# A change to a kernel

A Trainium2 kernel in raw Bass. Each change is traced through the code before it is run; then its result is given, and at the end why.

## The inputs

From the reference program:

~~~python
kernel_name = 'mk_recurrent_d1_jaxref_r4_0fa64e'
~~~

The reference program's inputs, by name, type and shape:

~~~text
L0_attn_x: float32 [8, 512, 256]
L0_attn_Wq: float32 [256, 256]
L0_attn_Wk: float32 [256, 256]
L0_attn_Wv: float32 [256, 256]
L0_attn_Wo: float32 [256, 256]
L0_attn_Wf: float32 [16, 256]
L0_attn_delta: float32 [16]
L0_attn_norm_weight: float32 [256]
L0_ffn_gate_w: float32 [8, 256]
L0_ffn_w_gate: float32 [8, 1024, 256]
L0_ffn_w_up: float32 [8, 1024, 256]
L0_ffn_w_down: float32 [8, 256, 1024]
~~~

## The kernel

This version passes the check below. Parts that the changes do not touch are left out, as marked.

~~~python
from contextlib import ExitStack
import numpy as np
import concourse.bass as bass
from concourse import mybir
ALU = mybir.AluOpType
ACT = mybir.ActivationFunctionType
AX = mybir.AxisListType
F32 = mybir.dt.float32
F32R = mybir.dt.float32r
I32 = mybir.dt.int32
U32 = mybir.dt.uint32
P = 128
B, N, D = 8, 512, 256
H, HD = 16, 16
E, I = 8, 1024
CAP = N // E * 2
TPB = N // P
NT = B * TPB
KD = D // P
NL = E + H
NLP = 32
HH = H // KD
G4 = 4
NG = H // G4
PAIR = 2 * HD
NPAIR = H // 2
MI = I // P
BW = 2 * KD * P + D
HALF = 2
HI, LO = 0, 1
PASSES = [(HI, HI), (HI, LO), (LO, HI)]
LN_EPS, RMS_EPS = 1e-5, 1e-6
TOPK_ROUND = 8
# ... lines 34 to 37 left out
def build(nc, x, w_attn, w_logit, delta, norm_w, w_experts, out):
# ... lines 39 to 45 left out
    with ExitStack() as whole:
        def sb_in(stack):
            return lambda name, shape, dt=F32: stack.enter_context(nc.sbuf_tensor(name, shape, dt))
        def ps_in(stack):
            return lambda name, shape: stack.enter_context(nc.psum_tensor(name, shape, F32))
        def sems_in(stack):
            def make(*names):
                made = [stack.enter_context(nc.semaphore(n)) for n in names]
                return made if len(made) > 1 else made[0]
            return make
        def pair_in(stack):
            make = sems_in(stack)
# ... lines 58 to 61 left out
        ident = sb("ident", [P, P])
# ... lines 63 to 75 left out
        xg, small, y_sb = sb("xg", [P, TPB, D]), sb("small", [P, TPB * D]), sb("y_sb", [P, TPB, D])
# ... lines 77 to 91 left out
        tri, ones, after = (consts[:, n * P:(n + 1) * P] for n in range(1, 4))
# ... lines 93 to 113 left out
def normalise(nc, stage, x_tiles, xn_tiles, w_attn, w_logit, delta, norm_w, ident, tri, ones, after, delta_row,
              logits, x_all, xn_stored, stat, w_in, attn_w, attn_raw, norm_col, arena, fixed):
    stack, sb, ps, sem, pair = stage
# ... lines 117 to 121 left out
    with stack:
# ... lines 123 to 140 left out
        with nc.Block() as block:
# ... lines 142 to 154 left out
            def _(pool):
# ... lines 156 to 177 left out
                def finish_root(p):
                    r = PARTS[p]
                    pool.wait_ge(root, p + 1)
                    for k in range(2):
                        at = 10 * p + 4 * k
# ... lines 183 to 209 left out
            def _(act):
# ... lines 211 to 228 left out
                def scaled(half):
                    act.wait_ge(nw, 10)
                    for t in range(2 * half, 2 * half + 2):
                        ins = act.activation(x_all[:, t, :], x_all[:, t, :], ACT.Identity,
                                             scale=rstd[:, t:t + 1], bias=shift[:, t:t + 1])
                    ins.then_inc(xn_done, 1)
# ... lines 235 to 265 left out
            def _(dve):
# ... lines 267 to 305 left out
                def scale_logits(half):
                    t = slice(half * NT // 2, (half + 1) * NT // 2)
                    dve.wait_ge(l_turned, (half + 1) * B // 2)
# ... lines 309 to 313 left out
                dve.tensor_tensor(xt0[:, LO, :, :], t_ps[i % 2][:, :, :], f32(xt0[:, HI, :, :]), ALU.subtract).then_inc(kept_lo, 1)
# ... lines 315 to 317 left out
            def _(pe):
                pe.wait_ge(consts, 7)
                def turn(i):
# ... lines 321 to 327 left out
                    for k in range(KD):
                        for t in range(TPB):
                            tile = b % B * TPB + t
                            mm = pe.transpose(t_ps[s][:, k, t * P:(t + 1) * P], x_all[:, tile, k * P:(k + 1) * P], ident[:, :])
                    mm.then_inc(t_done[s], 1)
                def project(b):
# ... lines 334 to 338 left out
                    for k in range(KD):
                        for t in range(TPB):
                            mm = pe.matmul(l_ps[s][t * NLP:(t + 1) * NLP, 0:P], wc[:, k, :],
                                           raw_t[b % HELD][:, k, t * P:(t + 1) * P],
                                           start=(k == 0), stop=(k == KD - 1), skip_group_check=True)
                    mm.then_inc(l_done[s], 1)
                def turn_back(b):
                    pe.wait_ge(l_read[b % 2], b // 2 + 1)
                    pe.transpose(lt_ps[:, b * TPB:(b + 1) * TPB, :].rearrange("p t n -> p (t n)"), l_sb[b % 2][:, :],
                                 ident[:, :]).then_inc(l_turned, 1)
                pe.wait_ge(wl_in, 16)
                for k in range(KD):
                    mm = pe.matmul(l_ps[1][:, P:P + NLP], ones[:, :], wl[:, k, :], start=(k == 0), stop=(k == KD - 1))
                mm.then_inc(summed, 1)
# ... lines 353 to 359 left out
def top_step(dve, topk, n, aff_t, top_val, top_at):
    r, step = n // 3, n % 3
    at = slice(r * TOPK_ROUND, (r + 1) * TOPK_ROUND)
    if n:
        dve.wait_ge(topk, n)
    if step == 0:
        dve.max(top_val[:, at], aff_t[:, :]).then_inc(topk, 1)
    elif step == 1:
        dve.max_index(top_at[:, at], top_val[:, at], aff_t[:, :]).then_inc(topk, 1)
    else:
        dve.match_replace(aff_t[:, :], top_val[:, at], aff_t[:, :], -1.0).then_inc(topk, 1)
def mixed(nc, stage, x, out, xn_dram, qk_dram, lb_tiles, s_dram, ffn_dram, w_experts, d_out, ident, tri, ones,
          after, delta_row, logits, qs0, qs1, e_row, xg, small, y_sb, x_all, xn_stored, stat,
          attn_in, attn_raw, norm_col, dec_more, dec_last, ahead, aff_t, top_val, top_at, top_idx, top_rev, batch_base, neg_lb, exp_rest, exp_tot,
          attn_w, wo_r, w_r, hid_r, xgt, topk, arena, fixed):
    stack, sb, ps, sem, pair = stage
# ... lines 376 to 378 left out
    K_PART, Q_PART = (HI, HI, LO), (HI, LO, HI)
    LOADS = 3 + 3 * 2
    SB = TPB * NG
# ... lines 382 to 388 stand in the diff
    GATE, UP, DOWN = 0, KD * P, 2 * KD * P
    ROUNDS = CAP // TOPK_ROUND
    TOP_STEPS = 3 * ROUNDS - 1
    MASKED = -1e30
# ... lines 393 to 408 stand in the diff
        if u % SB not in PLACES[place]:
            return None
        kind, later, m = PLACES[place][u % SB]
        b = u // SB + later
        return (kind, b, m) if 0 <= b < B else None
    order = {job: n for n, job in enumerate(FIRST)}
    for u in range(LAST):
        for where in PLACES:
            if job_of(where, u):
                order[job_of(where, u)] = len(order)
# ... lines 419 to 426 left out
    with stack:
# ... lines 428 to 471 left out
        up_ps = [ps(f"up_ps{s}", [P, 512]) for s in range(2)]
# ... lines 473 to 494 left out
        def a_of(t):
            return a_more if t < FREE and t % 2 else a_ps[:, :, :]
        def free_at(job):
            n = order[job]
            if n < len(FIRST):
                return max(0, n - 2)
            return n if bank_of(job) is m_ps else 0
        m_done, m_read, merge = sem("m_done"), sem("m_read"), sem("merge")
        soft, aff_exp, aff_turned = sem("soft"), sem("aff_exp"), sem("aff_turned")
        chain, a_step, lb_summed, rest_summed = pair("chain"), pair("a_step"), sem("lb_summed"), sem("rest_summed")
        tot_set, lb_turned, t_hi = sem("tot_set"), sem("lb_turned"), sem("t_hi")
        xn_done, shift_done, v_hi, v_lo = [sem(f"xn_done{b}") for b in range(B)], sem("shift_done"), sem("v_hi"), sem("v_lo")
        wo_scaled, wo_hi, wo_lo = sem("wo_scaled"), sem("wo_hi"), sem("wo_lo")
        xt_in, row_in, masked = pair("xt_in"), sem("row_in"), sem("masked")
        lb_in = [sem(f"lb_in{n}") for n in range(4)]
        st_in, qk_out, qk_th, qk_hi, lo_done = pair("st_in"), pair("qk_out"), sem("qk_th"), sem("qk_hi"), sem("lo_done")
        e_done, a_done, a_read, av_done = sem("e_done"), sem("a_done"), sem("a_read"), sem("av_done")
        row_exp, qs_done, inter_done = sem("row_exp"), sem("qs_done"), sem("inter_done")
        s_step, o_sq, o_hi, o_lo = sem("s_step"), sem("o_sq"), sem("o_hi"), sem("o_lo")
# ... lines 514 to 519 stand in the diff
                                                      sem("hl_done"), sem("dn_done"))
        r_step, x_in, s_in = sem("r_step"), sem("x_in"), sem("s_in")
        f_in, g2_done, c_step, o_done, o_out = sem("f_in"), sem("g2_done"), sem("c_step"), sem("o_done"), sem("o_out")
# ... lines 523 to 529 stand in the diff
            @block.sync
            def _(sp):
                def store_xn(b):
                    sp.wait_ge(xn_done[b], 1)
# ... lines 534 to 536 left out
                def load_x(b):
                    sp.wait_ge(xn_stored[b], 16)
                    sp.wait_ge(m_done, order["v", b - 2, 1] + 1)
                    for k in range(KD):
# ... lines 541 to 551 stand in the diff
                                         .broadcast_to([HH, HD, P])).then_inc(row_in, 16)
                def load_lb(n):
                    if n >= 4:
                        sp.wait_ge(e_done, 2 * n - (2 if n >= 6 else 6))
                    sp.dma_start(lb_of(n), lb_tiles[n // 2, n % 2 * HH:(n % 2 + 1) * HH, :].unsqueeze(0)
                                 .broadcast_to([P, HH, P])).then_inc(lb_here(n)[0], 16)
                def load_weights(n):
                    if n >= 2:
                        sp.wait_ge(w_lo, n - 1)
                    sp.dma_start(w_raw[n % 2][:, :], w_experts[n // MI, n % MI, :, :]).then_inc(w_in[n % 2], 16)
                def store_part(b, i):
                    n = 4 * b + i
                    sp.wait_ge(lo_done, n + 1)
                    if i == 0 and b >= 2:
                        sp.wait_ge(st_in[1], 16 * LOADS * 2 * (b - 1))
                    which, m = (K, i) if i < 2 else (Q, i - 2)
                    sp.dma_start(qk_dram[b % 2, which, :, m * P:(m + 1) * P, :].rearrange("l p n -> p l n"),
                                 f32(qk_r[n % 2][:, :, :])).then_inc(qk_out[n % 2], 16)
# ... lines 570 to 574 left out
                def load_stacks(ch):
# ... lines 576 to 584 left out
                    for g in range(3):
                        rows = qk_dram[b % 2, Q, Q_PART[g], :, cols].rearrange("(r p) n -> p r n", p=PAIR)
                        for h in range(2):
                            at = PAIR * g + HD * h
                            sp.dma_start(f32(q_st[s][at:at + HD, :, h, :]), rows[h * HD:(h + 1) * HD, :, :])\
                              .then_inc(st_in[s], 16)
                def store_s(ch):
                    sp.wait_ge(m_read, order["y", ch // TPB, ch % TPB] + 1)
# ... lines 593 to 608 left out
                def store_lb(p):
                    sp.wait_ge(lb_turned, 2 * p + 2)
                    sp.dma_start(lb_tiles.rearrange("(g t) h n -> (t h) g n", g=TPB)[:, GROUPS[p], :], lbt[p])\
                      .then_inc(d_out, 16)
                zero_rows = ffn_dram.rearrange("(p n) d -> p (n d)", p=P)
                for n in range(2):
                    load_weights(n)
                store_part(0, 0)
                store_lb(0)
                store_part(0, 1)
                sp.wait_ge(d_out, 16)
                sp.wait_ge(chain[0], CHAIN)
                for n in range(4):
                    load_lb(n)
                store_part(0, 2)
# ... lines 624 to 637 stand in the diff
                        store_xn(XN_STORES[u])
                    if u == AHEAD + 1:
                        sp.wait_ge(zero_set, 1)
                    if AHEAD + 1 <= u < AHEAD + 1 + B // 2:
# ... lines 642 to 652 stand in the diff
                        for n in range(B // 2):
                            fetch_s(n)
                    if 10 <= at <= 13 and b + 1 < B:
                        store_part(b + 1, at - 10)
                    if u % NG == 0 and u >= NG and u // NG + 1 < NT and (u // NG + 1) % TPB:
                        load_stacks(u // NG + 1)
                    if at == SB - 2 and b + 1 < B:
# ... lines 660 to 662 left out
                    if u == TS:
# ... lines 664 to 667 left out
                        sp.wait_ge(e_done, TS)
                        sp.wait_ge(m_done, order["x", E - 1, 3] + 1)
# ... lines 670 to 674 left out
                    if u == TS + 3:
                        fetch_s(B - 1)
                        sp.wait_ge(scattered, 16 * TPB * (2 * E - 1))
# ... lines 678 to 685 stand in the diff
                for n in range(F_EARLY, B):
                    sp.wait_ge(last_out[n - F_EARLY], 16)
                    fetch_f(n)
# ... lines 689 to 692 left out
            def _(pool):
# ... lines 694 to 697 left out
                def low(n):
                    pool.wait_ge(w_hi, n + 1)
                    pool.tensor_tensor(w_r[:, n % MI, LO, :], w_raw[n % 2][:, :], f32(w_r[:, n % MI, HI, :]),
                                       ALU.subtract).then_inc(w_lo, 1)
                def gather(e, half):
                    pool.wait_ge(topk, TOP_STEPS + 2)
                    if e == 0:
                        for b in range(half * TPB, (half + 1) * TPB):
                            pool.wait_ge(xn_stored[b], 16)
                    if half == 1:
                        pool.wait_ge(m_done, order["x", e, 1] + 1)
                    elif e >= 1:
                        pool.wait_ge(m_done, order["x", e - 1, 3] + 1)
                    for t in range(TPB):
                        b = half * TPB + t
# ... lines 713 to 719 stand in the diff
                    if n == 0:
                        pool.wait_ge(zeroed, 16 * B)
                    for t in range(TPB):
                        b = half * TPB + t
                        pool.indirect_dma_start(
# ... lines 725 to 727 left out
                            .then_inc(last_out[t] if n == 2 * E - 1 else scattered, 16)
                def scaled(b):
                    for t in range(b * TPB, (b + 1) * TPB):
                        ins = pool.tensor_scalar(x_all[:, t, :], x_all[:, t, :], mv[:, t, 0:1], rstd[:, t:t + 1],
                                                 ALU.subtract, ALU.mult)
                    ins.then_inc(xn_done[b], 1)
# ... lines 734 to 736 left out
                def gates_sum(p):
                    pool.wait_ge(attn_in[2], 32)
                    shape = [P, PART[p].stop - PART[p].start, H]
                    pool.tensor_tensor(z[p], logits[:, PART[p], E:NL], delta_row[:, :].unsqueeze(1).broadcast_to(shape),
# ... lines 741 to 789 left out
                for n in range(FREE // 2):
                    mask(n)
                pool.wait_ge(wo_hi, 1)
                pool.tensor_tensor(wo_r[:, LO, :, :], attn_raw[:, 3, :, :], f32(wo_r[:, HI, :, :]),
                                   ALU.subtract).then_inc(wo_lo, 1)
                for u in range(LAST):
                    n = u - AHEAD
                    if u % 2 == 0 and FREE - 2 <= u < TS - 2:
# ... lines 798 to 804 left out
                    if n % MI == 1 and n > 1:
                        scatter(n // MI - 1)
                    if u % SB == SB - 1 and u // SB + 1 < E:
                        gather(u // SB + 1, 0)
                    if u % SB == (MI if u >= SB else 11) and u // SB < E:
# ... lines 810 to 816 stand in the diff
                    pool.wait_ge(last_out[t], 16)
            @block.scalar
            def _(act):
                def evacuate(job):
                    kind, b, m = job
                    n = order[job]
                    bank = bank_of(job)
                    if kind in ("k", "q"):
                        act.wait_ge(m_done, n + 1)
                        if 1 <= n < len(FIRST):
                            act.wait_ge(m_read, n)
                        act.activation(th[:, :], bank[:, :], ACT.Tanh, scale=0.5).then_inc(qk_th, 1)
                    elif kind == "v":
                        act.wait_ge(m_done, n + 1)
                        act.activation(v_pad[:, 2 * m:2 * m + 2, :, 0:3:2, :].rearrange("p c r s d -> p (c r) s d"),
                                       bank[:, :].rearrange("p (r s d) -> p r s d", s=2, d=HD), ACT.Copy)\
                           .then_inc(m_read, 1)
                    elif kind == "x":
                        half, kk = m // 2, m % 2
                        act.wait_ge(m_done, n + 1)
# ... lines 837 to 839 left out
                        if b >= 1:
                            act.wait_ge(up_done, (b - 1) * STEPS + (half + 1) * MI)
                        act.activation(xgt[:, HI, kk, half * 512:(half + 1) * 512], bank[:, :], ACT.Copy)\
                           .then_inc(x_hi, 1)
                    elif kind == "t":
                        at = slice(m * D, (m + 1) * D)
                        act.wait_ge(m_done, n + 1)
                        act.activation(xt[b % 2][:, HI, :, at], bank[:, :].rearrange("p (k n) -> p k n", k=KD), ACT.Copy)\
                           .then_inc(t_hi, 1)
                    elif kind == "y":
                        ch = b * TPB + m
                        act.wait_ge(m_done, n + 1)
                        if ch >= 2:
                            act.wait_ge(s_out[ch % 2], 16 * (ch // 2))
                        act.activation(s_sb[ch % 2], m_ps[:, 0:D], ACT.Copy).then_inc(m_read, 1)
                def split(job):
                    kind, b, m = job
                    if kind in ("k", "q"):
                        n = 4 * b + IQ[kind, m]
                        whole = k_f if kind == "k" else qs[b % 2]
                        act.wait_ge(m_read, order[job] + 1)
                        if n >= 2:
                            act.wait_ge(qk_out[n % 2], 16 * (n // 2))
                        act.activation(qk_r[n % 2][:, HI, :], whole[:, m, :], ACT.Copy).then_inc(qk_hi, 1)
                def decays(t):
# ... lines 865 to 868 left out
                    if t >= FREE:
                        act.wait_ge(av_done, (t - (FREE if t < FREE + DECS else DECS)) // NG + 1)
# ... lines 871 to 874 left out
                    ins.then_inc(e_done, 1)
# ... lines 876 to 882 left out
                def o_halves(ch):
                    act.wait_ge(av_done, ch + 1)
                    if ch >= 1:
                        act.wait_ge(m_done, order["y", (ch - 1) // TPB, (ch - 1) % TPB] + 1)
                    act.activation(sq, o_both, ACT.Square).then_inc(o_sq, 1)
                    act.activation(ot[:, HI, :, :], o_both, ACT.Copy).then_inc(o_hi, 1)
# ... lines 889 to 894 stand in the diff
                        for b in UNDER[n]:
                            act.wait_ge(xn_stored[b], 16)
                    if e >= 1:
                        act.wait_ge(dn_done, (e - 1) * STEPS + MI + m + 1)
                    act.activation(w_r[:, m, HI, :], w_raw[n % 2][:, :], ACT.Copy).then_inc(w_hi, 1)
# ... lines 900 to 922 left out
                def scaled(b):
                    if b >= 4:
                        act.wait_ge(shift_done, 2)
                    for t in range(b * TPB, (b + 1) * TPB):
                        ins = act.activation(x_all[:, t, :], x_all[:, t, :], ACT.Identity,
                                             scale=rstd[:, t:t + 1], bias=shift[:, t:t + 1])
                    ins.then_inc(xn_done[b], 1)
                def out_weights():
# ... lines 931 to 934 left out
                    act.activation(wo_r[:, HI, :, :], attn_raw[:, 3, :, :], ACT.Copy).then_inc(wo_hi, 1)
# ... lines 936 to 947 left out
                act.activation(attn_w[:, HI, 2, :, :], attn_raw[:, 2, :, :], ACT.Copy).then_inc(v_hi, 1)
# ... lines 949 to 965 left out
                for u in range(LAST):
                    n = u - AHEAD
                    first, second = job_of("gate", u), job_of("down", u)
# ... lines 969 to 975 left out
                    if u % NG == 0 and NG <= u <= TS:
                        o_halves(u // NG - 1)
                    if u < FREE - DECS:
# ... lines 979 to 987 stand in the diff
                    if 0 <= n < XS:
                        act.wait_ge(h_done, n + 1)
                        if n == 0:
                            act.wait_ge(av_done, 2)
                        if n >= 2:
                            act.wait_ge(dn_done, n - 1)
# ... lines 994 to 1000 stand in the diff
                        split(second)
                    if u == TS + 2:
                        act.wait_ge(r_step, 1)
# ... lines 1004 to 1006 left out
                for f in range(B):
# ... lines 1008 to 1011 left out
                    elif f >= 2:
# ... lines 1013 to 1015 left out
            def _(dve):
                def evacuate(job):
                    kind, b, m = job
                    n = order[job]
                    bank = bank_of(job)
                    if kind in ("k", "q"):
                        whole = k_f if kind == "k" else qs[b % 2]
                        dve.wait_ge(qk_th, 4 * b + IQ[kind, m] + 1)
                        dve.scalar_tensor_tensor(out=whole[:, m, :], in0=th[:, :], scalar=1.0, in1=bank[:, :],
# ... lines 1025 to 1030 stand in the diff
                            out=kds[m % 2].rearrange("p k (h d) -> p k h d", d=HD),
                            in0=m_ps[:, 0:D].rearrange("p (k h d) -> p k h d", k=KD, d=HD), scalar=0.5,
                            in1=spread(exp_rest[:, b * TPB + m, :].rearrange("p (k h) -> p k h", k=KD), HD),
                            op0=ALU.mult, op1=ALU.mult)\
                           .then_inc(m_read, 1)
                    elif kind == "u":
                        advance(b, m, n)
                    elif kind == "x":
                        half, kk = m // 2, m % 2
                        dst = slice(half * 512, (half + 1) * 512)
                        dve.wait_ge(x_hi, 4 * b + m + 1)
                        dve.tensor_tensor(xgt[:, LO, kk, dst], bank[:, :], f32(xgt[:, HI, kk, dst]), ALU.subtract)\
                           .then_inc(m_read, 1)
                    elif kind == "t":
                        at = slice(m * D, (m + 1) * D)
                        dve.wait_ge(t_hi, 2 * (b - 1) + m + 1)
                        dve.tensor_tensor(xt[b % 2][:, LO, :, at], bank[:, :].rearrange("p (k n) -> p k n", k=KD),
                                          f32(xt[b % 2][:, HI, :, at]), ALU.subtract).then_inc(m_read, 1)
                    elif kind == "top":
                        dve.wait_ge(m_done, n + 1)
                        dve.wait_ge(base_set, 1)
                        dve.wait_ge(chain[1], 1)
                        dve.tensor_copy(qs1[:, 0, 4 * B * E:8 * B * E], m_ps[:, 0:4 * B * E]).then_inc(m_read, 1)
                        dve.wait_ge(m_read, n + 1)
# ... lines 1055 to 1066 left out
                def advance(b, c, n):
                    pairs = block_mask[:, :, :, :].rearrange("p j s d -> p (j s d)").unsqueeze(1).broadcast_to([P, KD, P])
                    new = m_ps[:, 0:D].rearrange("p (k n) -> p k n", k=KD)
                    at = 3 * b + c
                    dve.wait_ge(m_done, n + 1)
                    dve.wait_ge(inter_done, at)
                    if c == 0:
                        dve.tensor_tensor(state, new, pairs, ALU.mult).then_inc(m_read, 1)
# ... lines 1075 to 1078 left out
                    dve.wait_ge(m_read, order["u", b, c - 1] + 1)
# ... lines 1080 to 1083 left out
                    ins.then_inc(m_read, 1)
# ... lines 1085 to 1098 left out
                def score(t):
                    dve.wait_ge(a_done, t + 1)
                    dve.wait_ge(e_done, t + 1)
                    dve.scalar_tensor_tensor(out=dec_of(t), in0=a_of(t), scalar=0.25, in1=dec_of(t),
                                             op0=ALU.mult, op1=ALU.mult).then_inc(a_read, 1)
                def gated(n):
                    e, half = n // HALVES, n % HALVES
                    dve.wait_ge(dn_done, (n + 1) * MI)
# ... lines 1107 to 1115 left out
                def combine(f):
# ... lines 1117 to 1121 left out
                    for t in range(TPB):
                        at = slice(t * D, (t + 1) * D)
# ... lines 1124 to 1142 left out
                def scaled(b):
                    for t in range(b * TPB, (b + 1) * TPB):
                        ins = dve.tensor_scalar(x_all[:, t, :], x_all[:, t, :], mv[:, t, 0:1], rstd[:, t:t + 1],
                                                ALU.subtract, ALU.mult)
                    ins.then_inc(xn_done[b], 1)
# ... lines 1148 to 1153 left out
                dve.tensor_tensor(aff, router, spread(peak[:, :], E), ALU.subtract).then_inc(soft, 1)
# ... lines 1155 to 1179 left out
                for u in range(LAST):
# ... lines 1181 to 1188 left out
                    if 0 <= n < XS:
                        dve.wait_ge(up_done, n + 1)
                        dve.wait_ge(t_done, n + 1)
                        dve.tensor_tensor(up_ps[n % 2][:, :], sg[:, :], up_ps[n % 2][:, :], ALU.mult).then_inc(h_done, 1)
# ... lines 1193 to 1198 left out
                    if 0 <= n < XS:
                        dve.wait_ge(hh_done, n + 1)
                        dve.tensor_tensor(hid_r[n % 2][:, LO, :], up_ps[n % 2][:, :], f32(hid_r[n % 2][:, HI, :]),
                                          ALU.subtract).then_inc(hl_done, 1)
                    if u % NG == 0 and NG <= u <= TS:
                        dve.wait_ge(o_hi, u // NG)
# ... lines 1205 to 1211 stand in the diff
                    if second:
                        evacuate(second)
                        split(second)
# ... lines 1215 to 1219 left out
                gated(2 * E - 1)
# ... lines 1221 to 1223 left out
            def _(pe):
                def make(job):
                    kind, b, m = job
                    bank = bank_of(job)
                    if free_at(job):
                        pe.wait_ge(m_read, free_at(job))
                    if kind in ("k", "q"):
                        if kind == "k" and m == 0 and b >= 1:
                            pe.wait_ge(m_read, order["t", b, 1] + 1)
                        sec = 0 if kind == "q" else 1
                        for j, (wp, xp) in enumerate(PASSES):
                            for kk in range(KD):
                                mm = pe.matmul(bank[:, :], attn_w[:, wp, sec, kk, m * P:(m + 1) * P], xt[b % 2][:, xp, kk, :],
                                               start=(j == 0 and kk == 0),
                                               stop=(j == len(PASSES) - 1 and kk == KD - 1))
                    elif kind == "t":
                        if b >= 2:
                            pe.wait_ge(xt_in[b % 2], 16 * KD * (b // 2))
                        for kk in range(KD):
                            for t in range(2 * m, 2 * m + 2):
                                x = f32(xt[b % 2][:, LO, kk, t * P:(t + 1) * P]) if b >= 2 else \
                                    x_all[:, b * TPB + t, kk * P:(kk + 1) * P]
                                mm = pe.transpose(m_ps[:, (2 * kk + t % 2) * P:(2 * kk + t % 2 + 1) * P], x, ident[:, :])
                    elif kind == "v":
                        if b == 0:
                            pe.wait_ge(v_lo, 1)
                        for c in range(2):
                            at = slice((2 * m + c) * P, (2 * m + c + 1) * P)
                            for j, (xp, wp) in enumerate(PASSES):
                                for kk in range(KD):
                                    mm = pe.matmul(bank[:, c * D:(c + 1) * D], xt[b % 2][:, xp, kk, at], attn_w[:, wp, 2, kk, :],
                                                   start=(c == 0 and j == 0 and kk == 0),
                                                   stop=(j == len(PASSES) - 1 and kk == KD - 1), skip_group_check=True)
                    elif kind == "kt":
                        for kk in range(KD):
                            mm = pe.transpose(m_ps[:, kk * P:(kk + 1) * P], k_f[:, kk, m * P:(m + 1) * P], ident[:, :])
                    elif kind == "u":
                        for kk in range(KD):
                            for j in range(G4):
                                rows = slice(PAIR * j, PAIR * (j + 1))
                                mm = pe.matmul(m_ps[rows, kk * P:(kk + 1) * P], kds[m % 2][:, kk, rows],
                                               v_pad[:, m, kk * G4:(kk + 1) * G4, 0:3:2, :], start=(kk == 0),
                                               stop=True, skip_group_check=True)
                    elif kind == "x":
                        half, kk = m // 2, m % 2
# ... lines 1269 to 1275 stand in the diff
                        pe.wait_ge(o_lo, b * TPB + m + 1)
                        if b == 0 and m == 0:
                            pe.wait_ge(wo_lo, 1)
                        for j, (xp, wp) in enumerate(PASSES):
                            for kk in range(KD):
                                mm = pe.matmul(m_ps[:, 0:D], ot[:, xp, kk, :], wo_r[:, wp, kk, :], start=(j == 0 and kk == 0),
                                               stop=(j == len(PASSES) - 1 and kk == KD - 1))
                    elif kind == "top":
                        pe.wait_ge(topk, TOP_STEPS + 1)
                        pe.transpose(m_ps[:, 0:P], top_rev[:, :], ident[:, :])
                        mm = pe.transpose(m_ps[:, P:2 * P], top_idx[:, :], ident[:, :])
                    mm.then_inc(m_done, 1)
                def scores(t):
# ... lines 1289 to 1293 left out
                    if t >= 2:
                        pe.wait_ge(a_read, t if t >= FREE else t - 1)
                    for j in range(G4 // 2):
                        r = g * G4 // 2 + j
                        mm = pe.matmul(a_of(t)[:, 2 * j:2 * j + 2, :], k_st[ch % 2][:, r, :], q_st[ch % 2][:, r, :, :],
                                       start=(j == 0), stop=True, skip_group_check=True)
                    mm.then_inc(a_done, 1)
                def squares(ch):
                    pe.wait_ge(sq_added, ch + 1)
                    for j in range(G4):
                        mm = pe.matmul(o_ps[PAIR * j:PAIR * (j + 1), D + ch:D + ch + 1], sq[:, 0, PAIR * j:PAIR * (j + 1)],
                                       one_col[:, :], start=True, stop=True, skip_group_check=True)
                    mm.then_inc(sq_summed, 1)
                def values(ch):
                    b, c = ch // TPB, ch % TPB
                    pe.wait_ge(m_read, order["v", b, c // 2] + 1)
# ... lines 1310 to 1312 left out
                    if c >= 1:
                        pe.wait_ge(m_read, order["u", b, c - 1] + 1)
                        pe.wait_ge(qs_done, b + 1)
                        for k in range(KD):
                            for j in range(G4):
                                mm = pe.matmul(o_ps[PAIR * j:PAIR * (j + 1), k * P:(k + 1) * P],
# ... lines 1319 to 1321 left out
                        mm.then_inc(inter_done, 1)
                    pe.wait_ge(a_read, NG * (ch + 1))
                    for kk in range(KD):
                        for late in range(2):
                            for j in range(G4):
                                h = (kk * G4 + j) * 2 + late
                                pads = v_pad[:, c, kk * G4 + j, :, :].rearrange("p a d -> p (a d)")
                                mm = pe.matmul(o_ps[PAIR * j:PAIR * (j + 1), kk * P:(kk + 1) * P],
                                               pads[:, late * HD:late * HD + PAIR],
                                               dec_of(NG * ch + h // G4)[:, h % G4, :],
                                               start=(c == 0 and kk == 0 and late == 0), stop=(late == 1),
                                               skip_group_check=True)
# ... lines 1334 to 1350 stand in the diff
                    gate_up(n, GATE, g_ps).then_inc(g_done, 1)
                def up(n):
                    if n >= 2:
                        pe.wait_ge(hl_done, n - 1)
                    gate_up(n, UP, up_ps[n % 2]).then_inc(up_done, 1)
                def down(n):
                    p, m = n % 2, n % MI
                    pe.wait_ge(hl_done, n + 1)
                    if n == 0:
                        pe.wait_ge(lb_turned, 4)
                        pe.wait_ge(a_read, FREE)
                    for j in range(TPB):
                        if m == 0 and j % 2 == 0 and n >= MI:
                            pe.wait_ge(y_read, 2 * (n // MI - 1) + j // 2 + 1)
                        for q, (a, b) in enumerate(PASSES):
                            mm = pe.matmul(y_ps[:, j, :], hid_r[p][:, a, j * P:(j + 1) * P], w_r[:, m, b, DOWN:DOWN + D],
                                           start=(m == 0 and q == 0 and j % 2 == 0),
                                           stop=(m == MI - 1 and q == len(PASSES) - 1), skip_group_check=True)
                    mm.then_inc(dn_done, 1)
                def sums(p):
# ... lines 1371 to 1380 left out
                    for g in range(GROUPS[p].start, GROUPS[p].stop):
                        mm = pe.transpose(lbt_ps[:, g, :], lb[:, g * 8:(g + 1) * 8, :].rearrange("p t h -> p (t h)"),
                                          ident[:, :])
                    mm.then_inc(lb_turned, 1)
                make(FIRST[0])
                pe.wait_ge(soft, 5)
                for c in range(2):
                    mm = pe.transpose(aff_ps[:, c * P:(c + 1) * P], kd[:, c * P:(c + 1) * P], ident[:, :])
                mm.then_inc(aff_turned, 1)
                for job in FIRST[1:4]:
                    make(job)
# ... lines 1392 to 1397 stand in the diff
                    first, second = job_of("gate", u), job_of("down", u)
                    if 0 <= n < XS:
                        gate(n)
                    if first:
                        make(first)
# ... lines 1403 to 1406 left out
                    if job_of("values", u):
                        make(job_of("values", u))
# ... lines 1409 to 1413 left out
                    if 1 <= n <= XS:
                        down(n - 1)
                    if second:
                        make(second)
# ... lines 1418 to 1449 left out
~~~

## The check

Each version is built for the chip and then run in the instruction-level simulator with its race detector on. The run must end, and the outputs must be finite and agree with the reference within bounds. A version can fail by a data race, a semaphore race, a deadlock, NaN or inf, wrong values, a read of memory that it has not written, or a refusal by the build. The simulator fills memory that was never written with NaN and refuses most reads of bytes that still belong to an earlier tile.

## Change 1, to the kernel above

~~~diff
--- before.py
+++ after.py
@@ -382,7 +382,7 @@
     HALVES = B // TPB
     STEPS = HALVES * MI
     AHEAD = 8
-    XN_STORES = {3: 4, 5: 5, 8: 6, 10: 7}
+    XN_STORES = {3: 4, 7: 5, 8: 6, 10: 7}
     UNDER = {2: (0,), 3: (0, 1), 4: (2, 3), 5: (3, 4), 6: (5, 6), 7: (6, 7)}
     TS, XS = B * SB, E * STEPS
     LAST = AHEAD + XS + 1
@@ -393,16 +393,16 @@
     DECS = 5
     FREE = 8
     F_EARLY = TPB
-    BESIDE_JOB = (3, 2, 2, 9, 0)
-    FIRST = [("k", 0, 0), ("k", 0, 1), ("q", 0, 0), ("q", 0, 1), ("v", 0, 0), ("v", 0, 1)]
+    BESIDE_JOB = (3, 2, 2, 4, 0, 5)
+    FIRST = [("k", 0, 0), ("k", 0, 1), ("q", 0, 0), ("q", 0, 1), ("v", 0, 0), ("v", 0, 1), ("kt", 0, 0)]
     AFTER_GATE = {0: ("kt", 0, 0), 1: ("v", 0, 1), 2: ("kt", 0, 1), 3: ("x", 0, 0), 4: ("t", 1, 0), 6: ("x", 0, 1), 7: ("kt", 0, 2),
                   8: ("t", 1, 1), 9: ("k", 1, 0), 10: ("k", 1, 1), 11: ("q", 1, 0), 12: ("q", 1, 1), 13: ("v", 1, 0),
                   14: ("x", 0, 2), 15: ("x", 0, 3)}
     AFTER_VALUES = {4: ("u", 0, 0), 8: ("u", 0, 1), 12: ("u", 0, 2)}
     AFTER_DOWN = {1: ("y", -1, 3), 5: ("y", 0, 0), 9: ("y", 0, 1), 14: ("y", 0, 2)}
     PLACES = {"gate": AFTER_GATE, "values": AFTER_VALUES, "down": AFTER_DOWN}
-    SPECIAL = {("gate", 1): None, ("gate", 3): None, ("down", 0): ("top", 0, 0), ("gate", 6): None,
-               ("down", 6): ("x", 0, 0), ("gate", 7): ("x", 0, 1), ("down", 7): ("kt", 0, 2)}
+    SPECIAL = {("gate", 0): ("top", 0, 0), ("gate", 1): None, ("gate", 3): None, ("down", 4): ("x", 0, 0),
+               ("gate", 5): ("x", 0, 1), ("gate", 6): None}
     def job_of(place, u):
         if (place, u) in SPECIAL:
             return SPECIAL[place, u]
@@ -514,6 +514,7 @@
         s_out, sq_added, sq_summed = pair("s_out"), sem("sq_added"), sem("sq_summed")
         zero_set, zeroed, base_set = sem("zero_set"), sem("zeroed"), sem("base_set")
         w_in, w_hi, w_lo = pair("w_in"), sem("w_hi"), sem("w_lo")
+        first_in = [sem(f"first_in{t}") for t in range(TPB)]
         gathered, x_hi, scattered, y_read = sem("gathered"), sem("x_hi"), sem("scattered"), sem("y_read")
         g_done, sg_done, t_done = sem("g_done"), sem("sg_done"), sem("t_done")
         up_done, h_done, hh_done, hl_done, dn_done = (sem("up_done"), sem("h_done"), sem("hh_done"),
@@ -523,7 +524,7 @@
         f_in = [sem(f"f_in{b}") for b in range(B)]
         last_out = [sem(f"last_out{t}") for t in range(TPB)]
         def block_of(u):
-            m = u % SB - 2 if u >= SB else u - 5
+            m = u % SB - 2 if u >= SB else u - 2 if u < 4 else u - 5 if u >= 7 else -1
             n = u // SB * MI + m
             return n if 0 <= m < MI and n < E * MI else None
         with nc.Block() as block:
@@ -541,11 +542,11 @@
                         sp.dma_start(f32(xt[b % 2][:, LO, k, :]).rearrange("p (t n) -> p t n", n=P),
                                      xn_dram[b * N:(b + 1) * N, k * P:(k + 1) * P].rearrange("(t p) n -> p t n", p=P))\
                           .then_inc(xt_in[b % 2], 16)
-                def load_rows(b, halves=range(KD)):
+                def load_rows(b):
                     if b >= 1:
                         sp.wait_ge(qs_done, b)
                         sp.wait_ge(tot_set, b)
-                    for kk in halves:
+                    for kk in range(KD):
                         for c in range(TPB):
                             sp.dma_start(e_row[:, kk, c * P:(c + 1) * P],
                                          lb_tiles[b * TPB + c, kk * HH:(kk + 1) * HH, :].unsqueeze(1)
@@ -624,14 +625,15 @@
                 store_xn(2)
                 for n in range(2):
                     sp.wait_ge(qk_out[n], 16)
+                store_part(0, 3)
                 load_keys(0)
-                store_part(0, 3)
-                load_rows(0, [0])
                 store_xn(3)
                 load_stacks(0)
+                store_lb(1)
                 load_stacks(1)
-                load_rows(0, [1])
-                store_lb(1)
+                for n in range(4, 6):
+                    load_lb(n)
+                load_rows(0)
                 for u in range(LAST):
                     b, at = u // SB, u % SB
                     if u in XN_STORES:
@@ -642,11 +644,13 @@
                         for n in range(2 * (u - AHEAD - 1), 2 * (u - AHEAD - 1) + 2):
                             sp.dma_start(zero_rows[:, n * TPB * D:(n + 1) * TPB * D],
                                          y_sb[:, :, :].rearrange("p t d -> p (t d)")).then_inc(zeroed, 16)
-                    if u >= 1 and block_of(u - 1) is not None and block_of(u - 1) + 2 < E * MI:
+                    if u >= 1 and block_of(u - 1) is not None and u > 3 and block_of(u - 1) + 2 < E * MI:
                         load_weights(block_of(u - 1) + 2)
+                    if u in (6, 7):
+                        load_weights(u - 4)
                     if at == 2 and b >= 1 and b + 1 < B:
                         load_x(b + 1)
-                    if at == 6 and b + 1 < B:
+                    if at == (9 if b == 0 else 6) and b + 1 < B:
                         load_rows(b + 1)
                     if u == TS - SB + 2:
                         sp.wait_ge(m_done, order["v", B - 1, 1] + 1)
@@ -678,8 +682,6 @@
                     if TS + 3 <= u < TS + 3 + F_EARLY:
                         sp.wait_ge(dn_done, XS - MI + (u - TS - 3) + 1)
                         fetch_f(u - TS - 3)
-                    if u in (0, 2):
-                        load_lb(u // 2 + 4)
                     if u >= FREE and u % 2 == 0 and (u + 4) // 2 < 2 * NT:
                         load_lb((u + 4) // 2)
                 sp.wait_ge(dn_done, XS)
@@ -713,7 +715,7 @@
                         pool.indirect_dma_start(
                             out=xg[:, t, :], out_offset=None, in_=xn_dram[0:(half + 1) * TPB * N, :],
                             in_offset=bass.IndirectOffsetOnAxis(ap=idx_all[:, e, b:b + 1], axis=0))\
-                            .then_inc(gathered, 16)
+                            .then_inc(first_in[t] if (e, half) == (0, 0) else gathered, 16)
                 def scatter(n):
                     e, half = n // HALVES, n % HALVES
                     pool.wait_ge(y_read, 2 * n + 2)
@@ -810,7 +812,7 @@
                         gather(u // SB, 1)
                     if block_of(u) is not None:
                         low(block_of(u))
-                    if u == 5:
+                    if u == 6:
                         scaled(6)
                 scatter(2 * E - 1)
                 for t in range(TPB):
@@ -889,6 +891,8 @@
                 def weights(n):
                     e, m = n // MI, n % MI
                     act.wait_ge(w_in[n % 2], 16 * (n // 2 + 1))
+                    if n < 2:
+                        act.wait_ge(e_done, FREE)
                     if n == 1:
                         act.wait_ge(d_out, 32)
                     if n in UNDER:
@@ -979,9 +983,9 @@
                         decays(u + DECS)
                     if FREE - 1 <= u < TS - 1:
                         decays(u + 1)
-                    if u in (2, 4):
-                        scaled(3 + u // 2)
-                    if u == 3:
+                    if u == 5:
+                        scaled(5)
+                    if u == 7:
                         rows(0)
                     if first:
                         split(first)
@@ -994,7 +998,9 @@
                         act.activation(hid_r[n % 2][:, HI, :], up_ps[n % 2][:, :], ACT.Copy).then_inc(hh_done, 1)
                     if block_of(u) is not None:
                         weights(block_of(u))
-                    if u % SB == 10 and u // SB + 1 < B:
+                    if u == 2:
+                        scaled(4)
+                    if u % SB == (11 if u < SB else 10) and u // SB + 1 < B:
                         rows(u // SB + 1)
                     if second:
                         evacuate(second)
@@ -1025,6 +1031,8 @@
                                                  op0=ALU.add, op1=ALU.mult).then_inc(m_read, 1)
                     elif kind == "kt":
                         dve.wait_ge(m_done, n + 1)
+                        if n < len(FIRST):
+                            dve.wait_ge(m_read, n)
                         if b % 2 == 0 and b <= 2 and m == 0:
                             dve.wait_ge(a_step[b // 2], A_STEPS)
                         dve.scalar_tensor_tensor(
@@ -1205,7 +1213,7 @@
                         dve.tensor_tensor(ot[:, LO, :, :], o_both, f32(ot[:, HI, :, :]), ALU.subtract).then_inc(o_lo, 1)
                     if u == 9:
                         scaled(7)
-                    if u == 5:
+                    if u == 7:
                         split(FIRST[3])
                     if MI <= n < XS and n % MI == 0:
                         gated(n // MI - 1)
@@ -1269,7 +1277,15 @@
                         if b == 0 and m == 0:
                             pe.wait_ge(soft, 6)
                             pe.wait_ge(a_step[1], 5)
-                        pe.wait_ge(gathered, 16 * TPB * (2 * b + half + 1))
+                        if b == 0 and half == 0:
+                            for t in range(TPB if m == 0 else 0):
+                                pe.wait_ge(first_in[t], 16)
+                                for k in range(KD):
+                                    mm = pe.transpose(up_ps[k][:, t * P:(t + 1) * P], xg[:, t, k * P:(k + 1) * P], ident[:, :])
+                                    if t == TPB - 1:
+                                        mm.then_inc(m_done, 1)
+                            return
+                        pe.wait_ge(gathered, 16 * TPB * (2 * b + half))
                         for t in range(TPB):
                             mm = pe.transpose(bank[:, t * P:(t + 1) * P], xg[:, t, kk * P:(kk + 1) * P], ident[:, :])
                     elif kind == "y":
@@ -1334,17 +1350,22 @@
                     mm.then_inc(av_done, 1)
                 def gate_up(n, sec, bank):
                     half, m = n // MI % HALVES, n % MI
-                    for j, (a, b) in enumerate(PASSES):
+                    passes = ((HI, HI), (LO, HI), (HI, LO)) if n == 0 else PASSES
+                    for j, (a, b) in enumerate(passes):
+                        if n == 0 and sec == GATE and b == LO:
+                            pe.wait_ge(m_read, order["x", 0, 1] + 1)
                         for k in range(KD):
                             at = sec + k * P
                             mm = pe.matmul(bank[:, :], w_r[:, m, a, at:at + P], xgt[:, b, k, half * 512:(half + 1) * 512],
-                                           start=(j == 0 and k == 0), stop=(j == len(PASSES) - 1 and k == KD - 1))
+                                           start=(j == 0 and k == 0), stop=(j == len(passes) - 1 and k == KD - 1))
                     return mm
                 def gate(n):
                     e, half, m = n // STEPS, n // MI % HALVES, n % MI
                     if half == 0:
                         pe.wait_ge(w_lo, e * MI + m + 1)
-                    if m == 0:
+                    if n == 0:
+                        pe.wait_ge(x_hi, 2)
+                    elif m == 0:
                         pe.wait_ge(m_read, order["x", e, 2 * half + 1] + 1)
                     if n >= 1:
                         pe.wait_ge(t_done, n)
@@ -1392,6 +1413,7 @@
                 sums(0)
                 make(FIRST[4])
                 make(FIRST[5])
+                make(FIRST[6])
                 sums(1)
                 for u in range(LAST):
                     n = u - AHEAD
~~~

### Trace

1. Hunks in diff order.
 - `XN_STORES`: batch 5's `xn` store moves from u=5 to u=7.
 - `BESIDE_JOB`, `FIRST`, `SPECIAL`: ("kt",0,0) joins `FIRST`, "top" moves to gate 0, and the two first x jobs move to down 4 and gate 5. This touches `order`, `m_done`, `m_read`.
 - `first_in[0..3]`: four new semaphores.
 - `block_of`: expert weight blocks 0 and 1 move to u=2,3, and blocks 2..7 stay at u=7..12.
 - `load_rows` loses `halves`. The SP prologue is reordered, with `load_lb(4)`, `load_lb(5)` before the loop.
 - SP loop: the `load_weights` condition gains `u > 3`, `load_weights(u - 4)` is added at u=6,7, and `load_rows(1)` moves to u=9.
 - Pool: `gather` increments `first_in[t]` for (0,0), and `scaled(6)` moves to u=6.
 - ACT: `weights` n<2 waits `e_done`. `scaled(4)`, `scaled(5)`, `rows(0)`, `rows(1)` move.
 - DVE: kt waits `m_read`, and `split(FIRST[3])` moves to u=7.
 - PE: the first x job transposes into `up_ps[0]`, `up_ps[1]`. Gate 0 has another pass order and other waits. `make(FIRST[6])` is added.

2. The order table. `FIRST` gives 0..6, with kt00=6. Then top=7 (u=0), kt01=8 (u=2), t10=9, u00=10, x00=11 (u=4), x01=12 and y00=13 (u=5), kt02=14 (u=7). ("y",-1,3) at u=1 gives b=-1 and is None. No job stands between x00 and x01.

3. Is `m_done` still one per job? x00 emits, at t=3, one increment after `up_ps[0]` and one after `up_ps[1]`. x01 runs `range(0)` and returns before `mm.then_inc`. The total is two, and `m_done` reaches 12 when bank k=0 is complete and 13 when k=1 is. The Trainium skill states that matmuls complete in program order, so `act.wait_ge(m_done, n + 1)` with n=11 and n=12 names finished banks. The body of `bank_of` is left out, so whether it returns these banks cannot be checked here.

4. Is the first gather counted properly elsewhere? `gathered` now lacks the first 64. For (b=0, half=1) the wait is 16*4*(0+1)=64, and for (1,0) it is 128. These match increments that begin with gather (0,1). Each `first_in[t]` gets one 16. `gather(0,1)` overwrites `xg` after `m_done >= 13`, which covers every early transpose. The counts agree.

5. Can gate 0 read `xgt` too early? The first two passes use b=HI after `x_hi >= 2`. The LO pass waits `m_read >= order["x",0,1]+1` = 13. `up(0)` writes `up_ps[0]` behind that wait on the same engine, so both LO reads of the banks are over. Closed by `pe.wait_ge(m_read, order["x", 0, 1] + 1)`.

6. kt00 in the prologue: `free_at` is max(0,6-2)=4, so both k evacuations are in `k_f` before PE transposes it. DVE's added `dve.wait_ge(m_read, n)` with n=6 keeps its increment behind those of the v jobs on ACT. The DVE prologue loop is left out. `BESIDE_JOB` and `FIRST` each grow by one.

7. Does `weights(0)` on ACT at u=2 wait for itself? `decays(u + DECS)` for u=0,1,2 makes tiles 5, 6, 7, and at u=2 it stands before `weights`. `e_done >= 8` is then supplied, given five decays in the unseen prologue. `weights(1)` at u=3 waits `d_out >= 32`, from `store_lb(1)`, now in the SP prologue and fed by PE's `sums(1)`, also before the loop. No cycle shows.

8. xn stores: `scaled(4)` u=2 with store u=3, `scaled(5)` u=5 with store u=7, `scaled(6)` u=6 with store u=8, `scaled(7)` u=9 with store u=10. The producer is never later. ACT's `weights(6)` and `weights(7)` at u=11,12 find stores issued by u=10.

9. rows: ACT `rows(0)` stands at u=7, DVE's split at u=7. `load_rows(1)` at SP u=9 waits `qs_done >= 1`, and `rows(1)` on ACT comes at u=11. The order is kept as far as the printed lines show.

10. Expert weight loads by hand. `block_of`: u=0,1 give m=-2,-1, so None. u=2 gives 0, u=3 gives 1, u=4,5,6 give None, u=7 gives 2, u=8 gives 3, u=12 gives 7.
 SP prologue: `load_weights(0)` and `load_weights(1)`, so `w_in[0]`=16, `w_in[1]`=16.
 - u=3: `block_of(2)`=0, stopped by `u > 3`.
 - u=4: `block_of(3)`=1 is not None, `u > 3` holds, and 1+2<64. So `load_weights(3)` is issued, into `w_raw[1]`, with `w_in[1]` going to 32.
 - u=5: `block_of(4)` None.
 - u=6: `block_of(5)` None, and the new line issues `load_weights(2)` into `w_raw[0]`.
 - u=7: `block_of(6)` None, and the new line issues `load_weights(3)` a second time, into `w_raw[1]`, with `w_in[1]` going to 48.
 - u=8: `block_of(7)`=2, `load_weights(4)`. u=9: `load_weights(5)`, `w_in[1]` going to 64.
 Block 3 is loaded twice.

11. Is the second load of block 3 ordered with anything? Its only guard is `sp.wait_ge(w_lo, n - 1)`, that is `w_lo >= 2`, met by the Pool's `low(1)` at u=3. This wait already let the first copy go. SP never waits on `w_in[1]`. Two DMAs thus write the same bytes of `w_raw[1]` without a completion wait between them. The Trainium skill's DMA page says that two DMAs through one engine or queue are not ordered, and that only the completion semaphore orders them.

12. The readers. ACT `weights(3)` at u=8 waits `act.wait_ge(w_in[1], 16 * (3 // 2 + 1))` = 32. The first copy's 16 satisfies it, or parts of both copies do. Then `act.activation(w_r[:, m, HI, :], w_raw[n % 2][:, :], ...)` reads `w_raw[1]` while the repeated DMA may write it. The Pool's `low(3)` reads the same buffer behind `w_hi >= 4` only. Nothing orders these reads with the repeated write.

13. Further on, `weights(5)` at u=10 waits 48, which the two copies of block 3 plus the first load already give. It can therefore read block 3's bytes, or race with `load_weights(5)`. Every later odd block inherits the lead of 16. For even blocks, `w_in[0]` is 16 after block 0, 32 after block 2 and 48 after block 4, matching `16 * (n // 2 + 1)`.

14. Weighing. The x transposes, gate 0's split wait and the gather counts hold on the printed lines. The duplicated `load_weights(3)` is certain from the loop arithmetic on every schedule. Its first consequence is an unordered write of `w_raw[1]` against the earlier DMA, then against ACT's and Pool's reads. The ambiguous `w_in[1] >= 32` is a semaphore race from the same cause, and stale weights for block 5 would be the value fault behind it. The memory conflict arises as soon as the second DMA goes out at SP's u=7, before ACT's wait at u=8, so a data race is the forecast.

Verdict before the run: it fails with a data race (chance of passing: 4 in 100).

### Result

The version failed with a data race.

~~~text
RaceCondition: Single-core race (core 0)
WRITE(w_raw1) without proper synchronization with prior op WRITE(w_raw1) that updates w_in1 to 32, but this WRITE only waited on w_in1 >= 16. Both are SDMA packets (numbered per (queue, engine) ring, over the whole run, in the order their producers registered them): prior is packets on HWDGE queue of SP (qSPDynamicHW) engines 0,1,2,3,4,5,6,7,8,9,10,11,12,13,14,15 (#55 on engine 0); current is packets on HWDGE queue of SP (qSPDynamicHW) engines 0,1,2,3,4,5,6,7,8,9,10,11,12,13,14,15 (#67 on engine 0): same ring (engine 0), but no packet from #55 up to (not including) #67 carries DMB or WB, and a [cut]
Prior Instruction I-592 :  SP DMACopy wait:S[w_lo]>=2 out=[dt.float32@w_raw1_set:[[768, 128], [1, 768]]] in=[dt.float32@w_experts_set+294912:[[768, 128], [1, 768]]] queue=qSPDynamicHW mode=Copy oob_is_err=True cce_op=AluOpType.bypass single_packet=False ant_dge_precooked=True  update:S[w_in1]+=16
Current Instruction I-608 :  SP DMACopy wait:S[w_lo]>=2 out=[dt.float32@w_raw1_set:[[768, 128], [1, 768]]] in=[dt.float32@w_experts_set+294912:[[768, 128], [1, 768]]] queue=qSPDynamicHW mode=Copy oob_is_err=True cce_op=AluOpType.bypass single_packet=False ant_dge_precooked=True  update:S[w_in1]+=16
~~~

## Trying a fix

Steps 10 and 11 found this fault: I-592 is the `load_weights(3)` issued at u=4, I-608 its repeat at u=7, both behind `w_lo >= 2` and from the same source offset. The repair must leave one load per block; `u > 4` leaves the new u=6,7 loads.

~~~diff
--- before.py
+++ after.py
@@ -645,5 +645,5 @@
                             sp.dma_start(zero_rows[:, n * TPB * D:(n + 1) * TPB * D],
                                          y_sb[:, :, :].rearrange("p t d -> p (t d)")).then_inc(zeroed, 16)
-                    if u >= 1 and block_of(u - 1) is not None and u > 3 and block_of(u - 1) + 2 < E * MI:
+                    if u >= 1 and block_of(u - 1) is not None and u > 4 and block_of(u - 1) + 2 < E * MI:
                         load_weights(block_of(u - 1) + 2)
                     if u in (6, 7):
~~~

Blocks 2 and 3 now go out once, at u=6 and u=7, and block 4 follows at u=8, so `w_in[1]` reaches 32 for block 3 and 48 for block 5, as `weights` expects. `weights(2)` and `weights(3)` stand at u=7 and u=8, after their loads, so no cycle shows. The risk left is a second fault in the x transposes or in left-out lines such as `bank_of`, which the early stop could have hidden. Chance of passing: 86 in 100.

The patched version passed the check.

The run confirms that one load per block is enough for the check to pass; the patched version was not run on a chip. The patch cures the fault and adds no wait. It keeps the change's loads of blocks 2 and 3 at u=6 and u=7, and gives up only the early copy of block 3 at u=4. Leaving block 3 out of `if u in (6, 7):` would be another place to mend; that was not run.

## Why change 1 failed

The Trainium skill's DMA page gives the rule: one ring does not order two writes, and only the completion semaphore does. The starting kernel met it by loading each block once (blocks 0 and 1 before the loop, the rest through `block_of(u - 1) + 2`), behind `sp.wait_ge(w_lo, n - 1)`. For block `n` that wait stands behind `low(n - 2)`, which waits for `weights(n - 2)` and so for the completion of the buffer's previous load. For the repeat of block 3 the same wait reaches back only to block 1.

The two writes carry equal bytes, so that pair alone leaves the right data. A chip is still exposed through the count: `weights(5)` can pass its wait before block 5 lands (not run).

The trace in hindsight. Steps 10 and 11 decided it, and they hold. Recounting gives the same `order` values, `gathered` counts of 64 and 128, and `w_in[1]` values 16, 32, 48, 64.

Step 14 is false in "before ACT's wait at u=8": SP's u=7 and ACT's u=8 are on separate queues, and no printed wait puts the second load first. The race between the two loads does not need that order.

Steps 3, 6, 7 and 9 rested in part on left-out lines (`bank_of`, the prologue loops, `rows`). The patched version keeps those lines and passes, which settles them for the simulator. The excess count of step 13 is absent there, since block 3 is loaded once.

To carry over. When a prefetch schedule is split between a general rule and special-case trips, list the block each trip loads. Check that no block is missing, and that any repeat waits for the earlier load and its readers and is counted in the consumers' waits. Then compare the DMA semaphore's running total with each consumer's wait.
